# A change to a kernel

A Trainium2 kernel in Tile for eight cores. Each change is traced through the code before it is run; then its result is given, and at the end why.

## The inputs

From the reference program:

~~~python
kernel_name = 'mk_flamingo_gated_d1_seqx_r8_c4bdaf'
~~~

The reference program's inputs, by name, type and shape, before any split over the cores:

~~~text
x: bfloat16 [64, 64, 128]
ctx_1024: bfloat16 [64, 64, 128]
g_xattn: bfloat16 [1]
g_ffn: bfloat16 [1]
L0_ffn_shared_w1: bfloat16 [512, 128]
L0_ffn_shared_w2: bfloat16 [128, 512]
L0_ffn_experts_w1: bfloat16 [8, 512, 128]
L0_ffn_experts_w2: bfloat16 [8, 128, 512]
L0_ffn_gate_w: bfloat16 [8, 128]
~~~

## The kernel

This version passes the check below.

~~~python
import concourse.bass as bass
import concourse.tile as tile
from concourse import mybir
from concourse.replica_groups import get_dma_mask_from_physical, logical_to_physical_core_id
from concourse.libnrt import PhysicalAddress
F32 = mybir.dt.float32
BF16 = mybir.dt.bfloat16
ALU = mybir.AluOpType
ACT = mybir.ActivationFunctionType
ENG = mybir.EngineType
P = 128
TOK = 512
GROUPS = ((0, 1), (P, 2), (3 * P, 1))
NG = len(GROUPS)
NE = 8
NX = NE + 1
OWN = NE // 2
HID = 512
NJ = HID // P
LAG = 3
EPS = 1e-5
BATCH = 64
def input_shard_spec():
    return {
        "x": (("core_a", "core_b", "hbm"), None, None),
        "ctx_1024": (("core_a", "core_b", "hbm"), None, None),
        "L0_ffn_experts_w1": ("hbm", None, None),
        "L0_ffn_experts_w2": ("hbm", None, None),
    }
MINE = (1, 3, 5, 6)
MATE = (2, 4, 7, 8)
COLUMN = {e: c for c, e in enumerate(MINE + MATE)}
def kernel(tc, ins, outs):
    nc = tc.nc
    with (
        tc.sbuf_pool(name="const", bufs=1) as const,
        tc.sbuf_pool(name="work", bufs=1) as work,
        tc.sbuf_pool(name="hp", bufs=4) as hp,
        tc.psum_pool(name="pup", bufs=4) as pup,
        tc.psum_pool(name="pdn", bufs=3) as pdn,
        tc.psum_pool(name="ptr", bufs=1) as ptr,
    ):
        wT = [const.tile([P, 2, NJ, P], BF16, name=f"wT{e}") for e in range(NX)]
        recv = [work.tile([P, 8, nb, P], BF16, name=f"recv{g}") for g, (_, nb) in enumerate(GROUPS)]
        res = [work.tile([P, nb, P], BF16, name=f"res{g}") for g, (_, nb) in enumerate(GROUPS)]
        with tc.collective(replica_groups=[list(range(8))],
                           shared_outs=[r[:] for r in recv] + [wT[e][:] for e in MATE],
                           sems=2 * NG + OWN) as cc:
            with tc.manual_schedule(engines={ENG.PE, ENG.Activation, ENG.DVE, ENG.Pool, ENG.SP}):
                body(tc, nc, cc, ins, outs[0], const, work, hp, pup, pdn, ptr, wT, recv, res)
def body(tc, nc, cc, ins, out, const, work, hp, pup, pdn, ptr, wT, recv, res):
    def tokens(name, g):
        lo, nb = GROUPS[g]
        return ins[name].rearrange("b s d -> (b s) d")[lo:lo + nb * P].rearrange("(p b) d -> p b d", b=nb)
    xt = [work.tile([P, nb, P], BF16, name=f"xt{g}") for g, (_, nb) in enumerate(GROUPS)]
    kt = [work.tile([P, nb, P], BF16, name=f"kt{g}") for g, (_, nb) in enumerate(GROUPS)]
    gx = const.tile([P, 1], BF16, name="gx")
    gf = const.tile([P, 1], BF16, name="gf")
    gwt = const.tile([NE, P], BF16, name="gwt")
    nc.sync.dma_start(out=xt[0][:], in_=tokens("x", 0))
    nc.scalar.dma_start(out=kt[0][:], in_=tokens("ctx_1024", 0))
    nc.scalar.dma_start(out=kt[1][:], in_=tokens("ctx_1024", 1))
    nc.scalar.dma_start(out=xt[1][:], in_=tokens("x", 1))
    w1, w2 = {}, {}
    def load(which, first, n):
        dst, shape, name = ((w1, [P, n, NJ, P], "w1"), (w2, [P, n, HID], "w2"))[which]
        t = const.tile(shape, BF16, name=f"{name}_{first}")
        if first is None:
            src = (ins["L0_ffn_shared_w1"].rearrange("(p j) d -> p j d", j=NJ), ins["L0_ffn_shared_w2"][:, :])[which]
            nc.sync.dma_start(out=t[:, 0], in_=src)
            dst[0] = t[:, 0]
        else:
            nc.sync.dma_start(out=t[:], in_=(ew1[:, first:first + n], ew2[:, first:first + n])[which])
            for i in range(n):
                dst[MINE[first + i]] = t[:, i]
    ew1 = ins["L0_ffn_experts_w1"].rearrange("e (p j) d -> p e j d", j=NJ)
    ew2 = ins["L0_ffn_experts_w2"].rearrange("e d h -> d e h")
    load(0, 0, 1)
    load(0, None, 1)
    load(1, 0, 1)
    load(1, None, 1)
    nc.sync.dma_start(out=gwt[:], in_=ins["L0_ffn_gate_w"][:, :])
    load(0, 1, 1)
    load(1, 1, 1)
    load(0, 2, 2)
    nc.sync.dma_start(out=gf[:], in_=ins["g_ffn"][:].partition_broadcast(P))
    load(1, 2, 2)
    nc.sync.dma_start(out=xt[2][:], in_=tokens("x", 2))
    nc.sync.dma_start(out=kt[2][:], in_=tokens("ctx_1024", 2))
    ident = const.tile([P, P], BF16, name="ident")
    perm = const.tile([NE, NE], BF16, name="perm")
    perms = const.tile([NE, 2 * NE], BF16, name="perms")
    mhalf = const.tile([P, 2], F32, name="mhalf")
    tg = const.tile([P, 4], F32, name="tg")
    masks = {nb: const.tile([P, nb, nb, P], F32, name=f"mask{nb}") for nb in (1, 2)}
    zero = const.tile([P, P], BF16, name="zero")
    nc.vector.memset(ident[:], 0.0)
    nc.vector.memset(zero[:], 0.0)
    nc.gpsimd.affine_select(out=ident[:], in_=ident[:], compare_op=ALU.not_equal, fill=1.0,
                            base=0, pattern=[[-1, P]], channel_multiplier=1)
    nc.vector.memset(mhalf[:], -0.5)
    for nb in (1, 2):
        m, n = masks[nb], BATCH // nb
        nc.vector.memset(m[:], 0.0)
        for k in range(P // n):
            nc.vector.memset(m[k * n:k * n + n, :, :, k * n:k * n + n], 1.0)
    def triangle(nb):
        m = masks[nb]
        for b, c in ((0, slice(0, nb)), (1, slice(1, 2)), (1, slice(0, 1))):
            n = c.stop - c.start
            if b < nb:
                nc.gpsimd.affine_select(out=m[:, b, c], in_=m[:, b, c],
                                        compare_op=ALU.is_gt if (b, c.start) == (1, 0) else ALU.is_ge, fill=0.0,
                                        base=0, pattern=([[0, n]] if n > 1 else []) + [[1, P]],
                                        channel_multiplier=-1)
    triangle(1)
    nc.gpsimd.dma_start(out=gx[:], in_=ins["g_xattn"][:].partition_broadcast(P))
    nc.scalar.preload_act_table(ACT.Silu)
    st = {}
    both = lambda f: [f(g, nb) for g, (_, nb) in enumerate(GROUPS)]
    kT = both(lambda g, nb: work.tile([P, nb, P], BF16, name=f"kT{g}"))
    q = both(lambda g, nb: work.tile([P, nb, P], BF16, name=f"q{g}"))
    pT = both(lambda g, nb: work.tile([P, nb, nb, P], BF16, name=f"pT{g}"))
    x1 = both(lambda g, nb: work.tile([P, nb, P], F32, name=f"x1_{g}"))
    xn = both(lambda g, nb: work.tile([P, nb, P], BF16, name=f"xn{g}"))
    xT = both(lambda g, nb: work.tile([P, nb, P], BF16, name=f"xT{g}"))
    acc = both(lambda g, nb: work.tile([P, nb, P], F32, name=f"acc{g}"))
    gates = both(lambda g, nb: work.tile([P, nb, NE], F32, name=f"gates{g}"))
    tiles = lambda g: range(GROUPS[g][1])
    sps, aps, gtmp = {}, {}, {}
    def copy(eng, dst, src):
        (eng.copy if eng is nc.scalar else eng.tensor_copy)(dst, src)
    def stats(src, g, tag):
        nb = GROUPS[g][1]
        s6 = work.tile([P, nb, 6], F32, name=f"s6{tag}{g}")
        mv = work.tile([P, nb, 2], F32, name=f"mv{tag}{g}")
        rs = work.tile([P, nb], F32, name=f"rs{tag}{g}")
        for b in tiles(g):
            nc.vector.bn_stats(s6[:, b], src[:, b])
        for b in tiles(g):
            nc.vector.bn_aggr(mv[:, b], s6[:, b])
        nc.vector.tensor_scalar(rs[:], mv[:, :, 1], EPS, None, ALU.add)
        nc.gpsimd.tensor_tensor(rs[:], rs[:], mhalf[:, 0:nb], ALU.pow)
        st[tag, g] = mv, rs
    def norm(dst, src, g, tag, eng):
        mv, rs = st[tag, g]
        for b in tiles(g):
            eng.tensor_scalar(dst[:, b], src[:, b], mv[:, b, 0:1], rs[:, b:b + 1], ALU.subtract, ALU.mult)
    def warm(n):
        wps = pdn.tile([P, P], F32, name="dps")
        for _ in range(n):
            nc.tensor.matmul(wps[:], lhsT=zero[:], rhs=zero[:], start=True, stop=True)
    def prep(e, which, eng):
        tps = pup.tile([P, NJ, P], BF16, name="ups")
        src = w1[e] if which == 0 else w2[e].rearrange("d (p j) -> d j p", j=NJ)
        for j in range(NJ):
            nc.tensor.transpose(tps[:, j], src[:, j], ident[:])
        copy(eng, wT[e][:, which], tps[:])
    def keys(g, eng):
        kps = ptr.tile([P, GROUPS[g][1], P], BF16, name="tps")
        for b in tiles(g):
            nc.tensor.transpose(kps[:, b], kt[g][:, b], ident[:])
        copy(eng, kT[g][:], kps[:])
    def scores(g):
        nb = GROUPS[g][1]
        sps[g] = pup.tile([P, nb, nb, P], F32, name="ups")
        for b in tiles(g):
            nc.tensor.matmul(sps[g][:, b], lhsT=kT[g][:, b], rhs=kT[g][:], start=True, stop=True)
    def masked(g):
        nc.vector.tensor_tensor(pT[g][:], sps[g][:], masks[GROUPS[g][1]][:], ALU.mult)
    def attend(g):
        aps[g] = pdn.tile([P, GROUPS[g][1], P], F32, name="dps")
        for c in tiles(g):
            nc.tensor.matmul(aps[g][:, c], lhsT=ident[:], rhs=q[g][:, c], start=True, stop=False)
            for b in tiles(g):
                nc.tensor.matmul(aps[g][:, c], lhsT=pT[g][:, b, c], rhs=q[g][:, b],
                                 start=False, stop=(b == GROUPS[g][1] - 1))
    def residual(g):
        nc.vector.scalar_tensor_tensor(x1[g][:], aps[g][:], tg[:, 0:1], xt[g][:], ALU.mult, ALU.add)
    def transposed(g, eng):
        xps = ptr.tile([P, GROUPS[g][1], P], BF16, name="tps")
        for b in tiles(g):
            nc.tensor.transpose(xps[:, b], xn[g][:, b], ident[:])
        copy(eng, xT[g][:], xps[:])
    def gate_rows():
        gps = ptr.tile([P, NE], F32, name="tps")
        nc.tensor.matmul(gps[:], lhsT=gwt[:], rhs=perm[:], start=True, stop=True)
        gwT = const.tile([P, NE], BF16, name="gwT")
        nc.scalar.copy(gwT[:], gps[:])
        return gwT
    def top2(g):
        nb = GROUPS[g][1]
        lps = ptr.tile([P, nb, NE], F32, name="tps")
        for b in tiles(g):
            nc.tensor.matmul(lps[:, b], lhsT=xT[g][:, b], rhs=rows[0][:], start=True, stop=True)
        lg = work.tile([P, nb, NE], F32, name=f"lg{g}")
        m8 = work.tile([P, nb, 8], F32, name=f"m8{g}")
        df = work.tile([P, nb, 1], F32, name=f"df{g}")
        th = work.tile([P, nb, 1], F32, name=f"th{g}")
        nc.vector.tensor_copy(lg[:], lps[:])
        for b in tiles(g):
            nc.vector.max(m8[:, b], lg[:, b])
        nc.vector.tensor_tensor(df[:], m8[:, :, 0:1], m8[:, :, 1:2], ALU.subtract)
        nc.scalar.activation(th[:], df[:], ACT.Tanh, scale=0.5)
        gtmp[g] = lg, m8, th
    def softmax2(g):
        lg, m8, th = gtmp[g]
        nb = GROUPS[g][1]
        ga = work.tile([P, nb, 1], F32, name=f"ga{g}")
        gb = work.tile([P, nb, 1], F32, name=f"gb{g}")
        t1 = work.tile([P, nb, NE], F32, name=f"t1{g}")
        t2 = work.tile([P, nb, NE], F32, name=f"t2{g}")
        v = nc.vector
        v.tensor_scalar(ga[:], th[:], tg[:, 1:2], None, ALU.mult)
        v.tensor_scalar(gb[:], th[:], tg[:, 3:4], tg[:, 2:3], ALU.mult, ALU.add)
        for b in tiles(g):
            v.tensor_scalar(t1[:, b], lg[:, b], m8[:, b, 0:1], ga[:, b], ALU.is_ge, ALU.mult)
            v.tensor_scalar(t2[:, b], lg[:, b], m8[:, b, 1:2], gb[:, b], ALU.is_ge, ALU.mult)
        v.tensor_tensor(gates[g][:], t1[:], t2[:], ALU.add)
    def share(i):
        for arm in tc.SwitchCoreId([ENG.Pool], n=128):
            rank = arm.logical % 8
            half = rank % 2
            here, there = (logical_to_physical_core_id(arm.logical - rank + r) for r in (rank, rank ^ 1))
            if i == 0:
                nc.gpsimd.tensor_copy(perm[:], perms[:, OWN * half:OWN * half + NE])
            to = PhysicalAddress.from_phys(there, node_id=arm.node_id_4)
            cc.remote_dma(wT[MATE[i]][:], wT[MINE[i]][:], remote_sem=cc.sems[i], pid=to.pnc, routing_id=to.rid,
                          dma_engine_mask=get_dma_mask_from_physical(here, there))
            count = bin(get_dma_mask_from_physical(there, here)).count("1")
            cc.wait_inc(cc.sems[i], count, acquire=[wT[MATE[i]][:]])
    warm(20)
    stats(xt[0], 0, "a")
    triangle(2)
    for k in range(2):
        nc.gpsimd.tensor_copy(perms[:, k * NE:(k + 1) * NE], ident[0:NE, 0:NE])
    keys(0, nc.vector)
    warm(4)
    nc.scalar.activation(tg[:, 0:1], gx[:], ACT.Tanh)
    scores(0)
    norm(q[0], xt[0], 0, "a", nc.vector)
    prep(1, 0, nc.scalar)
    masked(0)
    attend(0)
    residual(0)
    prep(0, 0, nc.scalar)
    prep(1, 1, nc.scalar)
    stats(x1[0], 0, "b")
    keys(1, nc.vector)
    prep(0, 1, nc.vector)
    scores(1)
    prep(3, 0, nc.scalar)
    stats(xt[1], 1, "a")
    share(0)
    norm(xn[0], x1[0], 0, "b", nc.vector)
    prep(3, 1, nc.scalar)
    transposed(0, nc.vector)
    share(1)
    nc.scalar.activation(tg[:, 1:2], gf[:], ACT.Tanh)
    nc.vector.tensor_scalar(tg[:, 2:3], tg[:, 1:2], 0.5, None, ALU.mult)
    nc.vector.tensor_scalar(tg[:, 3:4], tg[:, 1:2], -0.5, None, ALU.mult)
    steps = []
    for g, (_, nb) in enumerate(GROUPS):
        steps += [(g, e, s) for e in range(NX) for s in range(nb)]
    first = [steps.index((g, 0, 0)) for g in range(NG)]
    hid, dps, rows = {}, {}, []
    def up(k):
        g, e, s = steps[k]
        nb = GROUPS[g][1]
        js = NJ // nb
        ups = pup.tile([P, js, nb * P], F32, name="ups")
        for j in range(js):
            nc.tensor.matmul(ups[:, j], lhsT=wT[e][:, 0, s * js + j], rhs=xT[g][:], start=True, stop=True)
        hid[k] = hp.tile([P, js, nb, P], BF16, name="hid")
        nc.scalar.activation(hid[k][:], ups[:], ACT.Silu)
    def down(k):
        g, e, s = steps[k]
        nb = GROUPS[g][1]
        js = NJ // nb
        if s == 0:
            dps[g, e] = [pdn.tile([P, nb, P], F32, name="dps")]
        d = dps[g, e][0]
        for b in tiles(g):
            for j in range(js):
                nc.tensor.matmul(d[:, b], lhsT=hid[k][:, j, b], rhs=wT[e][:, 1, s * js + j],
                                 start=(s == 0 and j == 0 and b == 0), stop=(s == nb - 1 and j == js - 1),
                                 skip_group_check=True)
        if s == nb - 1:
            for b in tiles(g):
                gate = tg[:, 1:2] if e == 0 else gates[g][:, b, COLUMN[e]:COLUMN[e] + 1]
                nc.vector.scalar_tensor_tensor(
                    (res if e == NX - 1 else acc)[g][:, b], d[:, b], gate,
                    (x1 if e == 0 else acc)[g][:, b], ALU.mult, ALU.add)
    def gated(g):
        top2(g)
        softmax2(g)
    hooks = {
        1: [lambda: rows.append(gate_rows()), lambda: norm(q[1], xt[1], 1, "a", nc.vector), lambda: masked(1)],
        2: [lambda: prep(MINE[2], 0, nc.scalar), lambda: top2(0)],
        3: [lambda: attend(1), lambda: residual(1), lambda: prep(MINE[3], 0, nc.scalar)],
        4: [lambda: stats(x1[1], 1, "b"), lambda: softmax2(0)],
        5: [lambda: prep(MINE[2], 1, nc.vector), lambda: share(2)],
        6: [lambda: prep(MINE[3], 1, nc.vector), lambda: share(3)],
        8: [lambda: norm(xn[1], x1[1], 1, "b", nc.vector)],
        9: [lambda: transposed(1, nc.scalar)],
        10: [lambda: top2(1)],
        11: [lambda: softmax2(1), lambda: keys(2, nc.scalar)],
        12: [lambda: stats(xt[2], 2, "a"), lambda: scores(2)],
        14: [lambda: norm(q[2], xt[2], 2, "a", nc.vector), lambda: masked(2)],
        15: [lambda: attend(2)],
        16: [lambda: residual(2)],
        17: [lambda: stats(x1[2], 2, "b")],
        20: [lambda: norm(xn[2], x1[2], 2, "b", nc.vector)],
        22: [lambda: transposed(2, nc.scalar)],
        24: [lambda: top2(2)],
        26: [lambda: softmax2(2)],
    }
    for k in range(len(steps) + LAG):
        for f in hooks.get(k, ()):
            f()
        if k < len(steps):
            up(k)
        if k >= LAG:
            down(k - LAG)
            for g in range(NG):
                if k - LAG + 1 == (first[g + 1] if g + 1 < NG else len(steps)):
                    gather(tc, nc, cc, out, recv, res, g)
def gather(tc, nc, cc, out, recv, res, g):
    near, far = cc.sems[OWN + 2 * g:OWN + 2 * g + 2]
    lo, nb = GROUPS[g]
    ov = out.rearrange("b s d -> (b s) d").rearrange("(r t) d -> r t d", t=TOK)[:, lo:lo + nb * P]
    ov = ov.rearrange("r (p b) d -> p r b d", b=nb)
    for arm in tc.SwitchCoreId([ENG.Pool, ENG.SP], n=128):
        rank = arm.logical % 8
        phys = [logical_to_physical_core_id(arm.logical - rank + r) for r in range(8)]
        engines = [0] + [get_dma_mask_from_physical(phys[r], phys[0]) for r in range(1, 8)]
        count = [bin(m).count("1") for m in engines]
        if rank == 0:
            cc.wait_entry_barrier(synchronizes=[recv[g][:]])
            nc.sync.dma_start(out=ov[:, 0], in_=res[g][:])
            cc.wait_inc(near, sum(count[1:4]), acquire=[recv[g][:, 1:4]])
            cc.wait_inc(far, sum(count[4:8]), acquire=[recv[g][:, 4:8]])
            nc.sync.dma_start(out=ov[:, 1:4], in_=recv[g][:, 1:4])
            nc.sync.dma_start(out=ov[:, 4:8], in_=recv[g][:, 4:8])
        else:
            root = PhysicalAddress.from_phys(phys[0], node_id=arm.node_id_4)
            cc.remote_dma(recv[g][:, rank], res[g][:], remote_sem=near if rank < 4 else far, pid=root.pnc,
                          routing_id=root.rid, dma_engine_mask=engines[rank])
~~~

## The check

Each version is built for the chip and then run in the instruction-level simulator with its race detector on. The run must end, and the outputs must be finite and agree with the reference within bounds. A version can fail by a data race, a semaphore race, a deadlock, NaN or inf, wrong values, a read of memory that it has not written, or a refusal by the build. The simulator fills memory that was never written with NaN and refuses most reads of bytes that still belong to an earlier tile. Tile gives a tile its slot at its first write; tiles of one tag take their slots in the order in which the code first writes them, while other ready work may be reordered; a deadlock over slots is found when the kernel is built.

## Change 1, to the kernel above

~~~diff
--- before.py
+++ after.py
@@ -9,17 +9,18 @@
 ACT = mybir.ActivationFunctionType
 ENG = mybir.EngineType
 P = 128
-TOK = 512
-GROUPS = ((0, 1), (P, 2), (3 * P, 1))
-NG = len(GROUPS)
+NT = 4
+BATCH = 64
 NE = 8
 NX = NE + 1
 OWN = NE // 2
+MINE = (1, 3, 5, 6)
+MATE = (2, 4, 7, 8)
+COLUMN = {e: c for c, e in enumerate(MINE + MATE)}
 HID = 512
 NJ = HID // P
 LAG = 3
 EPS = 1e-5
-BATCH = 64
 def input_shard_spec():
     return {
         "x": (("core_a", "core_b", "hbm"), None, None),
@@ -27,9 +28,6 @@
         "L0_ffn_experts_w1": ("hbm", None, None),
         "L0_ffn_experts_w2": ("hbm", None, None),
     }
-MINE = (1, 3, 5, 6)
-MATE = (2, 4, 7, 8)
-COLUMN = {e: c for c, e in enumerate(MINE + MATE)}
 def kernel(tc, ins, outs):
     nc = tc.nc
     with (
@@ -41,26 +39,24 @@
         tc.psum_pool(name="ptr", bufs=1) as ptr,
     ):
         wT = [const.tile([P, 2, NJ, P], BF16, name=f"wT{e}") for e in range(NX)]
-        recv = [work.tile([P, 8, nb, P], BF16, name=f"recv{g}") for g, (_, nb) in enumerate(GROUPS)]
-        res = [work.tile([P, nb, P], BF16, name=f"res{g}") for g, (_, nb) in enumerate(GROUPS)]
+        recv = [work.tile([P, 8, P], BF16, name=f"recv{t}") for t in range(NT)]
+        res = [work.tile([P, P], BF16, name=f"res{t}") for t in range(NT)]
         with tc.collective(replica_groups=[list(range(8))],
                            shared_outs=[r[:] for r in recv] + [wT[e][:] for e in MATE],
-                           sems=2 * NG + OWN) as cc:
+                           sems=2 * NT + OWN) as cc:
             with tc.manual_schedule(engines={ENG.PE, ENG.Activation, ENG.DVE, ENG.Pool, ENG.SP}):
                 body(tc, nc, cc, ins, outs[0], const, work, hp, pup, pdn, ptr, wT, recv, res)
 def body(tc, nc, cc, ins, out, const, work, hp, pup, pdn, ptr, wT, recv, res):
-    def tokens(name, g):
-        lo, nb = GROUPS[g]
-        return ins[name].rearrange("b s d -> (b s) d")[lo:lo + nb * P].rearrange("(p b) d -> p b d", b=nb)
-    xt = [work.tile([P, nb, P], BF16, name=f"xt{g}") for g, (_, nb) in enumerate(GROUPS)]
-    kt = [work.tile([P, nb, P], BF16, name=f"kt{g}") for g, (_, nb) in enumerate(GROUPS)]
+    xa = work.tile([P, NT, P], BF16, name="xa")
+    ka = work.tile([P, NT, P], BF16, name="ka")
+    xt = [xa[:, t] for t in range(NT)]
+    kt = [ka[:, t] for t in range(NT)]
     gx = const.tile([P, 1], BF16, name="gx")
     gf = const.tile([P, 1], BF16, name="gf")
     gwt = const.tile([NE, P], BF16, name="gwt")
-    nc.sync.dma_start(out=xt[0][:], in_=tokens("x", 0))
-    nc.scalar.dma_start(out=kt[0][:], in_=tokens("ctx_1024", 0))
-    nc.scalar.dma_start(out=kt[1][:], in_=tokens("ctx_1024", 1))
-    nc.scalar.dma_start(out=xt[1][:], in_=tokens("x", 1))
+    rows = {n: ins[n].rearrange("b s d -> (b s) d").rearrange("(t p) d -> p t d", p=P) for n in ("x", "ctx_1024")}
+    ew1 = ins["L0_ffn_experts_w1"].rearrange("e (p j) d -> p e j d", j=NJ)
+    ew2 = ins["L0_ffn_experts_w2"].rearrange("e d h -> d e h")
     w1, w2 = {}, {}
     def load(which, first, n):
         dst, shape, name = ((w1, [P, n, NJ, P], "w1"), (w2, [P, n, HID], "w2"))[which]
@@ -73,79 +69,63 @@
             nc.sync.dma_start(out=t[:], in_=(ew1[:, first:first + n], ew2[:, first:first + n])[which])
             for i in range(n):
                 dst[MINE[first + i]] = t[:, i]
-    ew1 = ins["L0_ffn_experts_w1"].rearrange("e (p j) d -> p e j d", j=NJ)
-    ew2 = ins["L0_ffn_experts_w2"].rearrange("e d h -> d e h")
+    nc.sync.dma_start(out=xa[:, 0:1], in_=rows["x"][:, 0:1])
+    nc.scalar.dma_start(out=ka[:, 0:1], in_=rows["ctx_1024"][:, 0:1])
+    nc.scalar.dma_start(out=ka[:, 1:], in_=rows["ctx_1024"][:, 1:])
     load(0, 0, 1)
     load(0, None, 1)
     load(1, 0, 1)
+    nc.sync.dma_start(out=xa[:, 1:], in_=rows["x"][:, 1:])
     load(1, None, 1)
-    nc.sync.dma_start(out=gwt[:], in_=ins["L0_ffn_gate_w"][:, :])
     load(0, 1, 1)
     load(1, 1, 1)
+    nc.sync.dma_start(out=gwt[:], in_=ins["L0_ffn_gate_w"][:, :])
     load(0, 2, 2)
-    nc.sync.dma_start(out=gf[:], in_=ins["g_ffn"][:].partition_broadcast(P))
     load(1, 2, 2)
-    nc.sync.dma_start(out=xt[2][:], in_=tokens("x", 2))
-    nc.sync.dma_start(out=kt[2][:], in_=tokens("ctx_1024", 2))
+    nc.scalar.dma_start(out=gf[:], in_=ins["g_ffn"][:].partition_broadcast(P))
+    nc.scalar.preload_act_table(ACT.Silu)
     ident = const.tile([P, P], BF16, name="ident")
+    zero = const.tile([P, P], BF16, name="zero")
+    mask = const.tile([P, P], F32, name="mask")
     perm = const.tile([NE, NE], BF16, name="perm")
     perms = const.tile([NE, 2 * NE], BF16, name="perms")
-    mhalf = const.tile([P, 2], F32, name="mhalf")
-    tg = const.tile([P, 4], F32, name="tg")
-    masks = {nb: const.tile([P, nb, nb, P], F32, name=f"mask{nb}") for nb in (1, 2)}
-    zero = const.tile([P, P], BF16, name="zero")
+    mhalf = const.tile([P, 1], F32, name="mhalf")
+    tg = const.tile([P, 3], F32, name="tg")
     nc.vector.memset(ident[:], 0.0)
     nc.vector.memset(zero[:], 0.0)
     nc.gpsimd.affine_select(out=ident[:], in_=ident[:], compare_op=ALU.not_equal, fill=1.0,
                             base=0, pattern=[[-1, P]], channel_multiplier=1)
     nc.vector.memset(mhalf[:], -0.5)
-    for nb in (1, 2):
-        m, n = masks[nb], BATCH // nb
-        nc.vector.memset(m[:], 0.0)
-        for k in range(P // n):
-            nc.vector.memset(m[k * n:k * n + n, :, :, k * n:k * n + n], 1.0)
-    def triangle(nb):
-        m = masks[nb]
-        for b, c in ((0, slice(0, nb)), (1, slice(1, 2)), (1, slice(0, 1))):
-            n = c.stop - c.start
-            if b < nb:
-                nc.gpsimd.affine_select(out=m[:, b, c], in_=m[:, b, c],
-                                        compare_op=ALU.is_gt if (b, c.start) == (1, 0) else ALU.is_ge, fill=0.0,
-                                        base=0, pattern=([[0, n]] if n > 1 else []) + [[1, P]],
-                                        channel_multiplier=-1)
-    triangle(1)
+    nc.vector.memset(mask[:], 0.0)
+    for k in range(0, P, BATCH):
+        nc.vector.memset(mask[k:k + BATCH, k:k + BATCH], 1.0)
+    nc.gpsimd.affine_select(out=mask[:], in_=mask[:], compare_op=ALU.is_ge, fill=0.0,
+                            base=0, pattern=[[1, P]], channel_multiplier=-1)
     nc.gpsimd.dma_start(out=gx[:], in_=ins["g_xattn"][:].partition_broadcast(P))
-    nc.scalar.preload_act_table(ACT.Silu)
-    st = {}
-    both = lambda f: [f(g, nb) for g, (_, nb) in enumerate(GROUPS)]
-    kT = both(lambda g, nb: work.tile([P, nb, P], BF16, name=f"kT{g}"))
-    q = both(lambda g, nb: work.tile([P, nb, P], BF16, name=f"q{g}"))
-    pT = both(lambda g, nb: work.tile([P, nb, nb, P], BF16, name=f"pT{g}"))
-    x1 = both(lambda g, nb: work.tile([P, nb, P], F32, name=f"x1_{g}"))
-    xn = both(lambda g, nb: work.tile([P, nb, P], BF16, name=f"xn{g}"))
-    xT = both(lambda g, nb: work.tile([P, nb, P], BF16, name=f"xT{g}"))
-    acc = both(lambda g, nb: work.tile([P, nb, P], F32, name=f"acc{g}"))
-    gates = both(lambda g, nb: work.tile([P, nb, NE], F32, name=f"gates{g}"))
-    tiles = lambda g: range(GROUPS[g][1])
-    sps, aps, gtmp = {}, {}, {}
+    st, sps, aps, gtmp = {}, {}, {}, {}
+    per_tile = lambda name, shape, dt: [work.tile(shape, dt, name=f"{name}{t}") for t in range(NT)]
+    kT = per_tile("kT", [P, P], BF16)
+    q = per_tile("q", [P, P], BF16)
+    pT = per_tile("pT", [P, P], BF16)
+    x1 = per_tile("x1_", [P, P], F32)
+    xn = per_tile("xn", [P, P], BF16)
+    xT = per_tile("xT", [P, P], BF16)
+    acc = per_tile("acc", [P, P], F32)
+    gates = per_tile("gates", [P, NE], F32)
     def copy(eng, dst, src):
         (eng.copy if eng is nc.scalar else eng.tensor_copy)(dst, src)
-    def stats(src, g, tag):
-        nb = GROUPS[g][1]
-        s6 = work.tile([P, nb, 6], F32, name=f"s6{tag}{g}")
-        mv = work.tile([P, nb, 2], F32, name=f"mv{tag}{g}")
-        rs = work.tile([P, nb], F32, name=f"rs{tag}{g}")
-        for b in tiles(g):
-            nc.vector.bn_stats(s6[:, b], src[:, b])
-        for b in tiles(g):
-            nc.vector.bn_aggr(mv[:, b], s6[:, b])
-        nc.vector.tensor_scalar(rs[:], mv[:, :, 1], EPS, None, ALU.add)
-        nc.gpsimd.tensor_tensor(rs[:], rs[:], mhalf[:, 0:nb], ALU.pow)
-        st[tag, g] = mv, rs
-    def norm(dst, src, g, tag, eng):
-        mv, rs = st[tag, g]
-        for b in tiles(g):
-            eng.tensor_scalar(dst[:, b], src[:, b], mv[:, b, 0:1], rs[:, b:b + 1], ALU.subtract, ALU.mult)
+    def stats(src, t, tag):
+        s6 = work.tile([P, 6], F32, name=f"s6{tag}{t}")
+        mv = work.tile([P, 2], F32, name=f"mv{tag}{t}")
+        rs = work.tile([P, 1], F32, name=f"rs{tag}{t}")
+        nc.vector.bn_stats(s6[:], src)
+        nc.vector.bn_aggr(mv[:], s6[:])
+        nc.vector.tensor_scalar(rs[:], mv[:, 1:2], EPS, None, ALU.add)
+        nc.gpsimd.tensor_tensor(rs[:], rs[:], mhalf[:], ALU.pow)
+        st[tag, t] = mv, rs
+    def norm(dst, src, t, tag):
+        mv, rs = st[tag, t]
+        nc.vector.tensor_scalar(dst, src, mv[:, 0:1], rs[:], ALU.subtract, ALU.mult)
     def warm(n):
         wps = pdn.tile([P, P], F32, name="dps")
         for _ in range(n):
@@ -156,67 +136,58 @@
         for j in range(NJ):
             nc.tensor.transpose(tps[:, j], src[:, j], ident[:])
         copy(eng, wT[e][:, which], tps[:])
-    def keys(g, eng):
-        kps = ptr.tile([P, GROUPS[g][1], P], BF16, name="tps")
-        for b in tiles(g):
-            nc.tensor.transpose(kps[:, b], kt[g][:, b], ident[:])
-        copy(eng, kT[g][:], kps[:])
-    def scores(g):
-        nb = GROUPS[g][1]
-        sps[g] = pup.tile([P, nb, nb, P], F32, name="ups")
-        for b in tiles(g):
-            nc.tensor.matmul(sps[g][:, b], lhsT=kT[g][:, b], rhs=kT[g][:], start=True, stop=True)
-    def masked(g):
-        nc.vector.tensor_tensor(pT[g][:], sps[g][:], masks[GROUPS[g][1]][:], ALU.mult)
-    def attend(g):
-        aps[g] = pdn.tile([P, GROUPS[g][1], P], F32, name="dps")
-        for c in tiles(g):
-            nc.tensor.matmul(aps[g][:, c], lhsT=ident[:], rhs=q[g][:, c], start=True, stop=False)
-            for b in tiles(g):
-                nc.tensor.matmul(aps[g][:, c], lhsT=pT[g][:, b, c], rhs=q[g][:, b],
-                                 start=False, stop=(b == GROUPS[g][1] - 1))
-    def residual(g):
-        nc.vector.scalar_tensor_tensor(x1[g][:], aps[g][:], tg[:, 0:1], xt[g][:], ALU.mult, ALU.add)
-    def transposed(g, eng):
-        xps = ptr.tile([P, GROUPS[g][1], P], BF16, name="tps")
-        for b in tiles(g):
-            nc.tensor.transpose(xps[:, b], xn[g][:, b], ident[:])
-        copy(eng, xT[g][:], xps[:])
+    def keys(t, eng):
+        kps = ptr.tile([P, P], BF16, name="tps")
+        nc.tensor.transpose(kps[:], kt[t], ident[:])
+        copy(eng, kT[t][:], kps[:])
+    def scores(t):
+        sps[t] = ptr.tile([P, P], F32, name="tps")
+        nc.tensor.matmul(sps[t][:], lhsT=kT[t][:], rhs=kT[t][:], start=True, stop=True)
+    def masked(t):
+        nc.vector.tensor_tensor(pT[t][:], sps[t][:], mask[:], ALU.mult)
+    def attend(t):
+        aps[t] = ptr.tile([P, P], F32, name="tps")
+        nc.tensor.matmul(aps[t][:], lhsT=ident[:], rhs=q[t][:], start=True, stop=False)
+        nc.tensor.matmul(aps[t][:], lhsT=pT[t][:], rhs=q[t][:], start=False, stop=True)
+    def residual(t):
+        nc.vector.scalar_tensor_tensor(x1[t][:], aps[t][:], tg[:, 0:1], xt[t], ALU.mult, ALU.add)
+    def transposed(t, eng):
+        xps = ptr.tile([P, P], BF16, name="tps")
+        nc.tensor.transpose(xps[:], xn[t][:], ident[:])
+        copy(eng, xT[t][:], xps[:])
     def gate_rows():
         gps = ptr.tile([P, NE], F32, name="tps")
         nc.tensor.matmul(gps[:], lhsT=gwt[:], rhs=perm[:], start=True, stop=True)
         gwT = const.tile([P, NE], BF16, name="gwT")
         nc.scalar.copy(gwT[:], gps[:])
-        return gwT
-    def top2(g):
-        nb = GROUPS[g][1]
-        lps = ptr.tile([P, nb, NE], F32, name="tps")
-        for b in tiles(g):
-            nc.tensor.matmul(lps[:, b], lhsT=xT[g][:, b], rhs=rows[0][:], start=True, stop=True)
-        lg = work.tile([P, nb, NE], F32, name=f"lg{g}")
-        m8 = work.tile([P, nb, 8], F32, name=f"m8{g}")
-        df = work.tile([P, nb, 1], F32, name=f"df{g}")
-        th = work.tile([P, nb, 1], F32, name=f"th{g}")
+        gtmp["w"] = gwT
+    def top2(t):
+        lps = ptr.tile([P, NE], F32, name="tps")
+        nc.tensor.matmul(lps[:], lhsT=xT[t][:], rhs=gtmp["w"][:], start=True, stop=True)
+        lg = work.tile([P, NE], F32, name=f"lg{t}")
+        m8 = work.tile([P, 8], F32, name=f"m8{t}")
+        df = work.tile([P, 1], F32, name=f"df{t}")
+        th = work.tile([P, 1], F32, name=f"th{t}")
         nc.vector.tensor_copy(lg[:], lps[:])
-        for b in tiles(g):
-            nc.vector.max(m8[:, b], lg[:, b])
-        nc.vector.tensor_tensor(df[:], m8[:, :, 0:1], m8[:, :, 1:2], ALU.subtract)
+        nc.vector.max(m8[:], lg[:])
+        nc.vector.tensor_tensor(df[:], m8[:, 0:1], m8[:, 1:2], ALU.subtract)
         nc.scalar.activation(th[:], df[:], ACT.Tanh, scale=0.5)
-        gtmp[g] = lg, m8, th
-    def softmax2(g):
-        lg, m8, th = gtmp[g]
-        nb = GROUPS[g][1]
-        ga = work.tile([P, nb, 1], F32, name=f"ga{g}")
-        gb = work.tile([P, nb, 1], F32, name=f"gb{g}")
-        t1 = work.tile([P, nb, NE], F32, name=f"t1{g}")
-        t2 = work.tile([P, nb, NE], F32, name=f"t2{g}")
+        gtmp[t] = lg, m8, th
+    def softmax2(t):
+        lg, m8, th = gtmp[t]
+        ga = work.tile([P, 1], F32, name=f"ga{t}")
+        gb = work.tile([P, 1], F32, name=f"gb{t}")
+        t1 = work.tile([P, NE], F32, name=f"t1{t}")
+        t2 = work.tile([P, NE], F32, name=f"t2{t}")
+        wide = lambda a: a.broadcast_to([P, NE])
         v = nc.vector
-        v.tensor_scalar(ga[:], th[:], tg[:, 1:2], None, ALU.mult)
-        v.tensor_scalar(gb[:], th[:], tg[:, 3:4], tg[:, 2:3], ALU.mult, ALU.add)
-        for b in tiles(g):
-            v.tensor_scalar(t1[:, b], lg[:, b], m8[:, b, 0:1], ga[:, b], ALU.is_ge, ALU.mult)
-            v.tensor_scalar(t2[:, b], lg[:, b], m8[:, b, 1:2], gb[:, b], ALU.is_ge, ALU.mult)
-        v.tensor_tensor(gates[g][:], t1[:], t2[:], ALU.add)
+        v.tensor_tensor(t1[:], lg[:], wide(m8[:, 0:1]), ALU.is_ge)
+        v.tensor_tensor(ga[:], th[:], tg[:, 1:2], ALU.mult)
+        v.tensor_tensor(t2[:], lg[:], wide(m8[:, 1:2]), ALU.is_ge)
+        v.scalar_tensor_tensor(gb[:], ga[:], -0.5, tg[:, 2:3], ALU.mult, ALU.add)
+        v.tensor_tensor(t1[:], t1[:], wide(ga[:]), ALU.mult)
+        v.tensor_tensor(t2[:], t2[:], wide(gb[:]), ALU.mult)
+        v.tensor_tensor(gates[t][:], t1[:], t2[:], ALU.add)
     def share(i):
         for arm in tc.SwitchCoreId([ENG.Pool], n=128):
             rank = arm.logical % 8
@@ -229,120 +200,96 @@
                           dma_engine_mask=get_dma_mask_from_physical(here, there))
             count = bin(get_dma_mask_from_physical(there, here)).count("1")
             cc.wait_inc(cc.sems[i], count, acquire=[wT[MATE[i]][:]])
+    V, A = nc.vector, nc.scalar
     warm(20)
     stats(xt[0], 0, "a")
-    triangle(2)
     for k in range(2):
         nc.gpsimd.tensor_copy(perms[:, k * NE:(k + 1) * NE], ident[0:NE, 0:NE])
-    keys(0, nc.vector)
+    keys(0, V)
     warm(4)
     nc.scalar.activation(tg[:, 0:1], gx[:], ACT.Tanh)
     scores(0)
-    norm(q[0], xt[0], 0, "a", nc.vector)
-    prep(1, 0, nc.scalar)
+    norm(q[0][:], xt[0], 0, "a")
+    prep(1, 0, A)
     masked(0)
     attend(0)
     residual(0)
-    prep(0, 0, nc.scalar)
-    prep(1, 1, nc.scalar)
-    stats(x1[0], 0, "b")
-    keys(1, nc.vector)
-    prep(0, 1, nc.vector)
+    prep(0, 0, A)
+    prep(1, 1, A)
+    stats(x1[0][:], 0, "b")
+    keys(1, V)
+    prep(0, 1, A)
     scores(1)
-    prep(3, 0, nc.scalar)
+    prep(3, 0, A)
+    share(0)
+    norm(xn[0][:], x1[0][:], 0, "b")
+    transposed(0, V)
     stats(xt[1], 1, "a")
-    share(0)
-    norm(xn[0], x1[0], 0, "b", nc.vector)
-    prep(3, 1, nc.scalar)
-    transposed(0, nc.vector)
-    share(1)
     nc.scalar.activation(tg[:, 1:2], gf[:], ACT.Tanh)
     nc.vector.tensor_scalar(tg[:, 2:3], tg[:, 1:2], 0.5, None, ALU.mult)
-    nc.vector.tensor_scalar(tg[:, 3:4], tg[:, 1:2], -0.5, None, ALU.mult)
-    steps = []
-    for g, (_, nb) in enumerate(GROUPS):
-        steps += [(g, e, s) for e in range(NX) for s in range(nb)]
-    first = [steps.index((g, 0, 0)) for g in range(NG)]
-    hid, dps, rows = {}, {}, []
+    steps = [(t, e) for t in range(NT) for e in range(NX)]
+    hid, dps = {}, {}
     def up(k):
-        g, e, s = steps[k]
-        nb = GROUPS[g][1]
-        js = NJ // nb
-        ups = pup.tile([P, js, nb * P], F32, name="ups")
-        for j in range(js):
-            nc.tensor.matmul(ups[:, j], lhsT=wT[e][:, 0, s * js + j], rhs=xT[g][:], start=True, stop=True)
-        hid[k] = hp.tile([P, js, nb, P], BF16, name="hid")
+        t, e = steps[k]
+        ups = pup.tile([P, NJ, P], F32, name="ups")
+        for j in range(NJ):
+            nc.tensor.matmul(ups[:, j], lhsT=wT[e][:, 0, j], rhs=xT[t][:], start=True, stop=True)
+        hid[k] = hp.tile([P, NJ, P], BF16, name="hid")
         nc.scalar.activation(hid[k][:], ups[:], ACT.Silu)
     def down(k):
-        g, e, s = steps[k]
-        nb = GROUPS[g][1]
-        js = NJ // nb
-        if s == 0:
-            dps[g, e] = [pdn.tile([P, nb, P], F32, name="dps")]
-        d = dps[g, e][0]
-        for b in tiles(g):
-            for j in range(js):
-                nc.tensor.matmul(d[:, b], lhsT=hid[k][:, j, b], rhs=wT[e][:, 1, s * js + j],
-                                 start=(s == 0 and j == 0 and b == 0), stop=(s == nb - 1 and j == js - 1),
-                                 skip_group_check=True)
-        if s == nb - 1:
-            for b in tiles(g):
-                gate = tg[:, 1:2] if e == 0 else gates[g][:, b, COLUMN[e]:COLUMN[e] + 1]
-                nc.vector.scalar_tensor_tensor(
-                    (res if e == NX - 1 else acc)[g][:, b], d[:, b], gate,
-                    (x1 if e == 0 else acc)[g][:, b], ALU.mult, ALU.add)
-    def gated(g):
-        top2(g)
-        softmax2(g)
-    hooks = {
-        1: [lambda: rows.append(gate_rows()), lambda: norm(q[1], xt[1], 1, "a", nc.vector), lambda: masked(1)],
-        2: [lambda: prep(MINE[2], 0, nc.scalar), lambda: top2(0)],
-        3: [lambda: attend(1), lambda: residual(1), lambda: prep(MINE[3], 0, nc.scalar)],
-        4: [lambda: stats(x1[1], 1, "b"), lambda: softmax2(0)],
-        5: [lambda: prep(MINE[2], 1, nc.vector), lambda: share(2)],
-        6: [lambda: prep(MINE[3], 1, nc.vector), lambda: share(3)],
-        8: [lambda: norm(xn[1], x1[1], 1, "b", nc.vector)],
-        9: [lambda: transposed(1, nc.scalar)],
-        10: [lambda: top2(1)],
-        11: [lambda: softmax2(1), lambda: keys(2, nc.scalar)],
-        12: [lambda: stats(xt[2], 2, "a"), lambda: scores(2)],
-        14: [lambda: norm(q[2], xt[2], 2, "a", nc.vector), lambda: masked(2)],
-        15: [lambda: attend(2)],
-        16: [lambda: residual(2)],
-        17: [lambda: stats(x1[2], 2, "b")],
-        20: [lambda: norm(xn[2], x1[2], 2, "b", nc.vector)],
-        22: [lambda: transposed(2, nc.scalar)],
-        24: [lambda: top2(2)],
-        26: [lambda: softmax2(2)],
-    }
+        t, e = steps[k]
+        d = pdn.tile([P, P], F32, name="dps")
+        for j in range(NJ):
+            nc.tensor.matmul(d[:], lhsT=hid[k][:, j], rhs=wT[e][:, 1, j], start=(j == 0), stop=(j == NJ - 1))
+        gate = tg[:, 1:2] if e == 0 else gates[t][:, COLUMN[e]:COLUMN[e] + 1]
+        nc.vector.scalar_tensor_tensor((res if e == NX - 1 else acc)[t][:], d[:], gate,
+                                       (x1 if e == 0 else acc)[t][:], ALU.mult, ALU.add)
+    hooks = {k: [] for k in range(len(steps) + LAG)}
+    for t in range(1, NT):
+        z = NX * (t - 1)
+        if t > 1:
+            hooks[z] += [lambda t=t: keys(t, A), lambda t=t: stats(xt[t], t, "a")]
+            hooks[z + 1] += [lambda t=t: scores(t)]
+        hooks[z + 2] += [lambda t=t: norm(q[t][:], xt[t], t, "a"), lambda t=t: masked(t)]
+        hooks[z + 3] += [lambda t=t: attend(t)]
+        hooks[z + 4] += [lambda t=t: residual(t)]
+        hooks[z + 5] += [lambda t=t: stats(x1[t][:], t, "b")]
+        hooks[z + 7] += [lambda t=t: norm(xn[t][:], x1[t][:], t, "b")]
+        hooks[z + 8] += [lambda t=t: transposed(t, A)]
+    for t in range(NT):
+        z = NX * t
+        hooks[z + 1] += [lambda t=t: top2(t)]
+        hooks[z + 3] += [lambda t=t: softmax2(t)]
+    hooks[0] += [lambda: prep(3, 1, A), lambda: share(1)]
+    hooks[1] = [gate_rows] + hooks[1] + [lambda: prep(MINE[2], 0, A)]
+    hooks[2] += [lambda: prep(MINE[3], 0, A)]
+    hooks[3] += [lambda: prep(MINE[2], 1, V), lambda: share(2)]
+    hooks[4] += [lambda: prep(MINE[3], 1, A), lambda: share(3)]
     for k in range(len(steps) + LAG):
-        for f in hooks.get(k, ()):
+        for f in hooks[k]:
             f()
         if k < len(steps):
             up(k)
         if k >= LAG:
             down(k - LAG)
-            for g in range(NG):
-                if k - LAG + 1 == (first[g + 1] if g + 1 < NG else len(steps)):
-                    gather(tc, nc, cc, out, recv, res, g)
-def gather(tc, nc, cc, out, recv, res, g):
-    near, far = cc.sems[OWN + 2 * g:OWN + 2 * g + 2]
-    lo, nb = GROUPS[g]
-    ov = out.rearrange("b s d -> (b s) d").rearrange("(r t) d -> r t d", t=TOK)[:, lo:lo + nb * P]
-    ov = ov.rearrange("r (p b) d -> p r b d", b=nb)
+            if (k - LAG + 1) % NX == 0:
+                gather(tc, nc, cc, out, recv, res, (k - LAG) // NX)
+def gather(tc, nc, cc, out, recv, res, t):
+    near, far = cc.sems[OWN + 2 * t:OWN + 2 * t + 2]
+    ov = out.rearrange("b s d -> (b s) d").rearrange("(r t p) d -> t p r d", t=NT, p=P)[t]
     for arm in tc.SwitchCoreId([ENG.Pool, ENG.SP], n=128):
         rank = arm.logical % 8
         phys = [logical_to_physical_core_id(arm.logical - rank + r) for r in range(8)]
         engines = [0] + [get_dma_mask_from_physical(phys[r], phys[0]) for r in range(1, 8)]
         count = [bin(m).count("1") for m in engines]
         if rank == 0:
-            cc.wait_entry_barrier(synchronizes=[recv[g][:]])
-            nc.sync.dma_start(out=ov[:, 0], in_=res[g][:])
-            cc.wait_inc(near, sum(count[1:4]), acquire=[recv[g][:, 1:4]])
-            cc.wait_inc(far, sum(count[4:8]), acquire=[recv[g][:, 4:8]])
-            nc.sync.dma_start(out=ov[:, 1:4], in_=recv[g][:, 1:4])
-            nc.sync.dma_start(out=ov[:, 4:8], in_=recv[g][:, 4:8])
+            cc.wait_entry_barrier(synchronizes=[recv[t][:]])
+            nc.sync.dma_start(out=ov[:, 0], in_=res[t][:])
+            cc.wait_inc(near, sum(count[1:4]), acquire=[recv[t][:, 1:4]])
+            cc.wait_inc(far, sum(count[4:8]), acquire=[recv[t][:, 4:8]])
+            nc.sync.dma_start(out=ov[:, 1:4], in_=recv[t][:, 1:4])
+            nc.sync.dma_start(out=ov[:, 4:8], in_=recv[t][:, 4:8])
         else:
             root = PhysicalAddress.from_phys(phys[0], node_id=arm.node_id_4)
-            cc.remote_dma(recv[g][:, rank], res[g][:], remote_sem=near if rank < 4 else far, pid=root.pnc,
+            cc.remote_dma(recv[t][:, rank], res[t][:], remote_sem=near if rank < 4 else far, pid=root.pnc,
                           routing_id=root.rid, dma_engine_mask=engines[rank])
~~~

### Trace

**Step 1. The diff, hunk by hunk.**
- Constants: GROUPS becomes NT = 4 tiles of 128 tokens; MINE, MATE and COLUMN only move.
- `recv`/`res`: four of each, [P, 8, P] and [P, P]; semaphores become 2*4 + 4 = 12.
- Loads: `xa` and `ka` hold all tokens and `xt[t]`, `kt[t]` are slices; `gf` moves to the scalar queue.
- Masks: one [P, P] mask; `mhalf` is [P, 1]; `tg` loses column 3.
- `stats`, `norm`, `keys`, `transposed`, `top2`: single-tile shapes.
- `scores` moves from `pup` tag "ups" (4 slots) to `ptr` tag "tps" (1 slot); `attend` moves from `pdn` "dps" (3) to "tps".
- `softmax2`: broadcast `tensor_tensor` forms.
- Prologue: `prep(3, 1)` and `share(1)` move to hook 0; `stats(xt[1])` comes after `transposed(0, V)`.
- `steps`: 36 pairs, hooks generated per tile.
- `gather`: per tile, with view "(r t p) d -> t p r d".

**Step 2. Input views and memory.** `rows` maps token t*128 + p to (p, t), and `gather` maps r*512 + t*128 + p back the same way. `xa[:, 0:1]` and `xa[:, 1:]` cover all four slots before any read, and likewise for `ka`. The consumers' views agree with the loads.

**Step 3. Mask.** Batches of 64 give two diagonal blocks of ones. The affine_select keeps column >= partition, which is causal for pT[key, query]. The block memsets start at partitions 0 and 64. Nothing is left unwritten.

**Step 4. Gates.** `ga = th*tg1`, with t1 = (lg >= max1)*ga. `gb = -0.5*ga + tg2`, with tg2 = 0.5*tg1. The earlier code had gb = th*(-0.5*tg1) + 0.5*tg1, the same value. For the top entry the sum is ga + gb in both versions. All operands are in SBUF, and [P, 1] is widened along the free dimension. Values agree.

**Step 5. Weights and semaphores.** Does each `wT` half exist before its use? Experts 0 and 1 are prepared in the prologue, 2 comes from `share(0)`, 3 has half 0 in the prologue and half 1 at hook 0, and 4 comes from `share(1)` at hook 0. Expert 5 is prepared at hooks 1 and 3, expert 6 at hooks 2 and 4, before `up(5)` and `up(6)`; 7 and 8 follow at hooks 3 and 4. `perm` is written in `share(0)` before `gate_rows` at hook 1. `gates[0]` is written at hook 3, before `down(1)` at k = 4. Semaphores: `share` uses indices 0..3; `gather` uses 4 + 2t and 5 + 2t, at most 11 of 12. No index is shared.

**Step 6. PSUM space.** pup 4 + pdn 3 + ptr 1 = 8 banks. The largest tile is [P, 4, 128] F32 = 2048 B, one bank. The space fits.

**Step 7. Lifetimes on the one "tps" slot, prologue.** The code writes, in order:
- `keys(0, V)`: transpose, then copied at once.
- `scores(0)`: sps[0], read by `masked(0)`; between them only `norm`, and `prep(1, 0, A)`, which uses "ups".
- `attend(0)`: aps[0], read by `residual(0)` straight after.
- `keys(1, V)`: copied at once.
- `scores(1)`: sps[1]; its only reader is `masked(1)`, in `hooks[z + 2]` with z = 0, hence k = 2.
- `transposed(0, V)`: `xps = ptr.tile(...)`, still in the prologue.

So is sps[1] still live when xps needs the slot? Yes: no `masked(1)` lies between. The transpose into xps must wait for `masked(1)` to release the slot.

**Step 8. Can `masked(1)` run ahead?** It is a VectorE `tensor_tensor`. Its data (sps[1] and `mask`) are ready early, so data alone would let it move forward. The body, however, runs under `tc.manual_schedule(engines={ENG.PE, ENG.Activation, ENG.DVE, ENG.Pool, ENG.SP})`, which names VectorE and TensorE. Read as keeping each named engine in written order, the VectorE stream after `scores(1)` is: `norm(xn[0])`, the copy `xT[0] <- xps`, `stats(xt[1])`, the `tg` column 2 write, `norm(q[1])` at hook 2, then `masked(1)`. The Trainium skill's ScalarE/VectorE/GpSimdE queues are strict FIFO, so an emitted order is kept on the chip too.

The cycle is then closed:
- the TensorE transpose into xps waits for the slot, hence for `masked(1)`;
- `masked(1)` stands behind the VectorE copy of xps;
- that copy waits for the transpose.

TensorE is also held there, since `up(0)` and the rest follow the transpose. The implementation of `manual_schedule` is not printed; were it to let VectorE move ready work, this cycle would open.

**Step 9. Does the same pattern recur?** `gate_rows` at hook 1 also takes "tps" before `masked(1)` at hook 2. For t = 2, z = 9: hook 10 runs `scores(2)` and then `top2(1)`, because the second loop appends after the first. `lps` needs the slot while sps[2] waits for `masked(2)` at hook 11, and the VectorE copy `lg <- lps` precedes that `masked`. The same holds for t = 3 at hook 19. Aps is harmless: from hook z + 3 to z + 4 no other "tps" tile is written.

**Step 10. Comparison with the code before.** There sps[1] lay in "ups" with four slots. After `scores(1)` came `prep(3, 0)`, `prep(3, 1)` and `up(0)`, four tiles in all, and `masked(1)` at hook 1 preceded `up(1)`. That count fits written order exactly, and "tps" tiles were always evacuated within their own function. The moved tile takes that property away.

**Step 11. Other places.** `attend` accumulates with one start matmul and one follower in its bank. `down` opens and closes one group per tile. `hid` has 4 slots for LAG 3: `down(k - 3)` follows `up(k)`, four live, which fits. "dps" tiles are filled and read in the same call. None of these fails.

**Step 12. Weighing.** The slot cycle of step 8 arises first, in the prologue, and does not depend on timing once VectorE follows written order. The forecast is a deadlock over the single "tps" slot, found when the kernel is built. The remaining chance rests on the scheduler moving `masked(1)` and its successors forward.

Verdict before the run: it deadlocks (chance of passing: 12 in 100).

### Result

The version deadlocked.

~~~text
concourse.bass_interp.DeadlockException: Deadlock detected!
Tile tps_687 (needed by I-688, InstMatmult from kernel.py::156) is waiting for a slot of tag 'tps' (without tag= or offset=, a tile's tag is its name) of pool 'ptr' (bufs=1); all of that tag's slots are held by tps_293.
If the tiles on a line above must be live at the same time, raise bufs= for their tag or give some of them another tag.
Core 0, ins I-689, InstTensorCopy from kernel.py::116 deadlocked waiting for instruction I-688, InstMatmult from kernel.py::156 to complete in instruction I-689
Core 0, ins I-693, InstBNStats from kernel.py::121 deadlocked waiting for instruction I-689, InstTensorCopy from kernel.py::116 to start in instruction I-693
Core 0, ins I-694, InstBNStatsAggregate from kernel.py::122 deadlocked waiting for instruction I-693, InstBNStats from kernel.py::121 to complete in instruction I-694
Core 0, ins I-695, InstTensorScalarPtr from kernel.py::123 deadlocked waiting for instruction I-694, InstBNStatsAggregate from kernel.py::122 to complete in instruction I-695
Core 0, ins I-696, InstTensorTensor from kernel.py::124 deadlocked waiting for instruction I-695, InstTensorScalarPtr from kernel.py::123 to complete in instruction I-696
Core 0, ins I-698, InstTensorScalarPtr from kernel.py::229 deadlocked waiting for instruction I-695, InstTensorScalarPtr from kernel.py::123 to start in instruction I-698
Core 0, ins I-700, InstMatmult from kernel.py::137 deadlocked waiting for instruction I-688, InstMatmult from kernel.py::156 to start in instruction I-700
Core 0, ins I-701, InstMatmult from kernel.py::137 deadlocked waiting for instruction I-700, InstMatmult from kernel.py::137 to start in instruction I-701
Core 0, ins I-702, InstMatmult from kernel.py::137 deadlocked waiting for instruction I-701, InstMatmult from kernel.py::137 to start in instruction I-702
Core 0, ins I-702, InstMatmult from kernel.py::137 deadlocked waiting for instruct
~~~

## Trying a fix

Steps 7 to 9 found this. I-688 is the transpose for xps (tps_687), tps_293 likely sps[1], and I-689 the copy of step 8; the message is cut. The repair must put masked(t) directly after scores(t), for every t, which keeps the scores in ptr.

~~~diff
--- before.py
+++ after.py
@@ -221,4 +221,5 @@
     prep(0, 1, A)
     scores(1)
+    masked(1)
     prep(3, 0, A)
     share(0)
@@ -250,6 +251,6 @@
         if t > 1:
             hooks[z] += [lambda t=t: keys(t, A), lambda t=t: stats(xt[t], t, "a")]
-            hooks[z + 1] += [lambda t=t: scores(t)]
-        hooks[z + 2] += [lambda t=t: norm(q[t][:], xt[t], t, "a"), lambda t=t: masked(t)]
+            hooks[z + 1] += [lambda t=t: scores(t), lambda t=t: masked(t)]
+        hooks[z + 2] += [lambda t=t: norm(q[t][:], xt[t], t, "a")]
         hooks[z + 3] += [lambda t=t: attend(t)]
         hooks[z + 4] += [lambda t=t: residual(t)]
~~~

Each score tile is now read before another "tps" tile is written: before transposed(0, V) in the prologue, and before top2(1) and top2(2) at hooks 10 and 19. Between attend(t) and residual(t) no "tps" tile is written. Space is unchanged at 8 banks, and pT[t] is written once, before attend(t). The remaining risk is a fault the deadlock hid, such as in the broadcast gates or the new transfers; tracing shows none. Chance of passing: 88 in 100.

The patched version passed the check.

The run confirms that reading the scores sooner ends the slot wait; whether the repeats at hooks 10 and 19 need the second hunk was not tested alone, and the patched version was not run on a chip. The patch cures the fault and keeps the one "tps" slot. For t from 1 on it gives up `masked(t)` behind `norm(q[t])`. "must put masked(t) directly after scores(t), for every t" is false: any place before the next "tps" tile serves, as for t = 0.

## Why change 1 failed

The rule comes from the message: with `bufs=1`, a "tps" tile waits until the slot's holder is released, so the holder's last reader must not itself wait for an instruction that needs the next "tps" tile. Here `masked(1)`, the reader of sps[1], stood on VectorE behind the copy of xps, and xps needed the slot of sps[1]. In the first kernel `scores` used "ups" with four slots, and each "tps" tile was evacuated within its own function.

On a chip. The build stops while the instructions are being ordered, so no program exists and nothing reaches a chip.

The trace in hindsight. The forecast was right and reached by the real cause. Step 7 decided it; step 8 closed the cycle.

Step 8 is false in its stream: between the `tg` column 2 write and "`norm(q[1])` at hook 2" come the VectorE instructions of `top2(0)` at hook 1. The cycle is unaffected.

Step 11 is false in '"dps" tiles are filled and read in the same call': the two tiles of `warm` are never read.

The repeats in step 9, at hooks 1, 10 and 19, recount correctly, but no failing run shows them; the patched version has none, since each `masked(t)` now comes before the next "tps" tile. Step 8's assumption about `manual_schedule`, whose code is not printed, is borne out by the waits "to start" on VectorE, as far as the message goes before it is cut; it does not reach `masked(1)`.

To carry over. When a change moves a tile to a one-slot tag under a manual schedule, list every later first write of that tag up to the tile's last reader, across prologue and hooks, and check whether that reader stands, on its own engine, behind an instruction that waits, directly or through another engine, for one of them.
